# A change to a kernel

A Trainium2 kernel in Tile for eight cores. Each change is traced through the code before it is run; then its result is given, and at the end why.

## The inputs

From the reference program:

~~~python
kernel_name = 'mk_macaron_d2_jaxref_r8_62f761'
~~~

The reference program's inputs, by name, type and shape, before any split over the cores:

~~~text
L0_attn_x: bfloat16 [4, 512, 128]
L0_attn_qkv_w: bfloat16 [3072, 128]
L0_attn_out_w: bfloat16 [128, 1024]
L0_attn_bias_p: bfloat16 [16, 1, 1]
L0_attn_bias_a: bfloat16 [16, 1, 1]
L0_attn_rope_freqs: bfloat16 [32]
L0_ffn_gate_w: bfloat16 [32, 128]
L0_ffn_gate_b: bfloat16 [32]
L0_ffn_w1: bfloat16 [32, 129, 512]
L0_ffn_w2: bfloat16 [32, 513, 128]
L1_attn_Wq: bfloat16 [128, 128]
L1_attn_Wk: bfloat16 [128, 128]
L1_attn_Wv: bfloat16 [128, 128]
L1_attn_Wo: bfloat16 [128, 128]
L1_ffn_w_gate: bfloat16 [352, 128]
L1_ffn_w_up: bfloat16 [352, 128]
L1_ffn_w_down: bfloat16 [128, 352]
~~~

## The kernel

This version passes the check below. Parts that the changes do not touch are left out, as marked.

~~~python
import numpy as np
import concourse.bass as bass
from concourse.replica_groups import get_hbm_peer
from concourse import mybir
BF = mybir.dt.bfloat16
F32 = mybir.dt.float32
FR = mybir.dt.float32r
F16 = mybir.dt.float16
I32 = mybir.dt.int32
A = mybir.AluOpType
AF = mybir.ActivationFunctionType
AX = mybir.AxisListType
G = [list(range(8))]
EPS = 1e-5
MAGIC = 1.5 * 2.0**22
RTIE = 1.0 + 2.0**-21
def input_shard_spec():
    e8 = ("core_a", "core_b", "hbm")
    return {
        "L0_attn_x": (("core_a", "core_b"), None, None),
        "L0_attn_out_w": (None, "hbm"),
        "L0_attn_bias_p": ("hbm", None, None),
# ... lines 23 to 60 left out
def kernel(tc, ins, outs):
    nc = tc.nc
    out = outs[0]
    V, S, T, P = nc.vector, nc.scalar, nc.tensor, nc.gpsimd
# ... lines 65 to 72 left out
    with contextlib.ExitStack() as es:
        cp = es.enter_context(tc.sbuf_pool(name="const", bufs=1))
        wp = es.enter_context(tc.sbuf_pool(name="work", bufs=1))
        ps_sc = es.enter_context(tc.psum_pool(name="ps_sc", bufs=2))
        ps_acc = es.enter_context(tc.psum_pool(name="ps_acc", bufs=1))
        ps_mm = es.enter_context(tc.psum_pool(name="ps_mm", bufs=1))
        def ct(shape, dt, name):
            return cp.tile(shape, dt, name=name)
        mmc = [0]
        def mm_tile(name="mm", dt=F32, slot=None):
            if slot is None:
                slot = mmc[0] % 2
                mmc[0] += 1
            return ps_mm.tile([128, 512 if dt == F32 else 1024], dt, name=name, tag="mm%d" % slot)
        def act_tables(set_id, ap):
            S.add_instruction(
                mybir.InstLoadActFuncSet(
                    act_func_set_id=set_id, name=nc.get_next_instruction_name(),
                    ins=[S.lower_ap(ap)], outs=[S.lower_ap(ap)],
                )
            )
        ET = mybir.EngineType
        es.enter_context(tc.manual_schedule(engines={ET.PE, ET.Activation, ET.DVE, ET.Pool}))
        fillers = []
        def F(n=1):
            for _ in range(n):
                if fillers:
                    fillers.pop(0)()
        pos = ct([128, 512], F32, "pos")
        P.iota(pos[:], [[1, 512]], base=0, channel_multiplier=0, allow_small_or_imprecise_dtypes=True)
        dist = wp.tile([128, 896], F32, name="dist", tag="ee", bufs=3)
# ... lines 104 to 107 left out
        S.dma_start(out=cst[:], in_=cst_d.ap())
# ... lines 109 to 146 left out
        wv1 = ct([128, 64], BF, "wv1")
# ... lines 148 to 162 left out
        identb = ct([128, 128], BF, "identb")
# ... lines 164 to 171 left out
        hg6 = ct([1, 1], F32, "hg6")
# ... lines 173 to 179 left out
        cosT = ct([128, 512], F32, "cosT")
        sinT = ct([128, 512], F32, "sinT")
        Lt = wp.tile([128, 8, 896], F32, name="Lt", tag="lt")
        Et = wp.tile([128, 8, 512], F32, name="Et", tag="every")
        VH = ct([128, 4, 8, 128], FR, "VH")
        wT = ct([128, 3, 512], BF, "wT")
        wR = ct([128, 2, 512], BF, "wR")
        owT = ct([128, 4, 128], F32, "owT")
        ang = wp.tile([128, 512], F32, name="ang", tag="ta", bufs=2)
        nn = wp.tile([128, 512], F32, name="nn", tag="tb", bufs=2)
        RB = 1.5 * 2.0**23
        C1 = 6.28125
        C2 = float(2 * np.pi - C1)
        PI = 3.1415925
# ... lines 194 to 205 left out
        def R(n):
            for _ in range(n):
                if ropes:
                    ropes.pop(0)()
        def sines():
            act_tables(9, hg6[:])
            S.activation(cosT[:], nn[:], AF.Sin)
            S.activation(sinT[:], ang[:], AF.Sin)
            P.tensor_scalar(sinT[:], sinT[:], cst[:, 256:257], None, A.mult)
            act_tables(10, hg6[:])
        def bias_tables(h0, h1):
            for h in range(h0, h1):
                S.activation(Lt[:, h, :], dist[:], AF.Ln, scale=pac[:, 1, h : h + 1], bias=1.0)
        def bias_factors():
            for h in range(8):
                S.activation(Et[:, h, :], Lt[:, h, 256:768], AF.Exp, scale=pac[:, 2, h : h + 1])
        def w_transposes(j):
            ps = ps_sc.tile([128, 2048], BF, name="wtp", tag="sc")
# ... lines 224 to 239 left out
        def gram(j):
            gp = ps_sc.tile([128, 2, 512], F32, name="gram", tag="sc")[:, 0, :]
            for t in range(4):
                w_ = wT[:, j, t * 128 : t * 128 + 128]
                T.matmul(gp[:, t * 128 : t * 128 + 128], w_, w_, start=True, stop=True)
            gj = wp.tile([128, 512], F32, name="gj", tag="pt", bufs=4)
            S.activation(gj[:], gp, AF.Square, accum_out=gs[:, j : j + 1])
        def gram_flag():
            gp = ps_sc.tile([128, 2, 512], F32, name="gram", tag="sc")[:, 0, :]
            T.matmul(gp[:, 0:2], onesf[:], gs[:], start=True, stop=True)
            V.tensor_copy(g2[:], gp[:, 0:2])
            V.tensor_scalar(uns[:], g2[:, 0:1], g2[:, 1:2], float(30.0**4 / 2.0**16), A.mult, A.is_ge)
            V.tensor_copy(unsi[:], uns[:])
            V.tensor_scalar(safe8[:], uns[:], -0.125, 0.125, A.mult, A.add)
        def bias_params():
            V.tensor_scalar(pac[:, 0:2, :], pa[:], 0.01, None, A.max)
            V.tensor_scalar(pac[:, 2, :], pac[:, 0, :], -1.0, None, A.mult)
            V.tensor_scalar(pac[:, 0, :], pac[:, 0, :], -8.0, None, A.mult)
        x32 = ct([128, 4, 128], F32, "x32")
        V.tensor_copy(x32[:], xb[:])
        def layernorm(x, nt, xn):
            st = wp.tile([128, nt, 6], F32, name="lnst", tag="lnst")
            mv = wp.tile([128, nt, 2], F32, name="lnmv", tag="lnmv")
            for t in range(nt):
                V.bn_stats(st[:, t, :], x[:, t, :])
            for t in range(nt):
                V.bn_aggr(mv[:, t, :], st[:, t, :])
            rs = wp.tile([128, nt], F32, name="lnrs", tag="lnrs")
            S.activation(rs[:], mv[:, :, 1], AF.Ln, bias=epsc[:, 0:1])
            S.activation(rs[:], rs[:], AF.Exp, scale=-0.5)
            for t in range(nt):
                V.tensor_scalar(xn[:, t, :], x[:, t, :], mv[:, t, 0:1], rs[:, t : t + 1], A.subtract, A.mult)
        def transpose_split(xn, nt, xh, xl):
            ps = mm_tile("xT")
            for t in range(nt):
                T.transpose(ps[:, t * 128 : t * 128 + 128], xn[:, t, :], ident)
            S.copy(xh, ps[:, 0 : nt * 128])
            V.tensor_tensor(xl, ps[:, 0 : nt * 128], xh, A.subtract)
        def quant(x, nb, np_, dst, floor, tag, xn=None, c=None, n0=0):
            am = wp.tile([np_, nb], F32, name="qam", tag=tag + "am")
            V.tensor_reduce(am[:], x, AX.X, A.max, apply_absolute_value=True)
            yield
            sc = wp.tile([np_, nb], F32, name="qsc", tag=tag + "sc")
            V.tensor_scalar(sc[:], am[:], 1.0 / 6.0, floor, A.mult, A.max)
            yield
            rs = wp.tile([np_, nb], F32, name="qrs", tag=tag + "rs")
# ... lines 286 to 302 left out
        def B(n):
            for _ in range(n):
                next(bg[0], None)
        gwT = ct([128, 64], BF, "gwT")
        def prep_gate():
            ps = mm_tile("gwps", BF)
            T.transpose(ps[:, 0:32], gwb[:], identb[0:32, 0:32])
            V.tensor_copy(gwT[:].rearrange("p (l e) -> p l e", l=2), ps[:, 0:32].unsqueeze(1).to_broadcast([128, 2, 32]))
        def moe(xn, xh, xl, idx):
# ... lines 312 to 315 left out
            v8 = wp.tile([64, 8], F32, name="v8", tag="v8")
            V.max(v8[:], lg[0:64, :])
            nm = wp.tile([64, 1], F32, name="nm", tag="nm")
            V.tensor_scalar(nm[:], v8[:, 0:1], -1.0, None, A.mult)
            ex = wp.tile([64, 512], F32, name="ex", tag="ex")
            sm = wp.tile([64, 1], F32, name="sm", tag="sm")
            S.activation(ex[:], lg[0:64, :], AF.Exp, bias=nm[:, 0:1], accum_out=sm[:])
            mk = wp.tile([64, 512], F32, name="mk", tag="mk")
            V.tensor_scalar(mk[:], lg[0:64, :], v8[:, 7:8], None, A.is_ge)
            F()
            rs = wp.tile([64, 1], F32, name="mrs", tag="mrs")
            V.reciprocal(rs[:], sm[:])
            M = wp.tile([64, 512], F32, name="M", tag="M")
# ... lines 329 to 332 left out
            MT = wp.tile([128, 4, 32], F32, name="MT", tag="MT")
            V.tensor_copy(MT[:].rearrange("p t e -> p (t e)"), mt[:, 0:128])
            F()
            mg = mm_tile("mg")
            for t in range(4):
                T.matmul(mg[:, 0:32], xn[:, t, :], MT[:, t, :], start=(t == 0), stop=(t == 3))
            F()
            ms = wp.tile([128, 8, 4], F32, name="ms", tag="ms")
            V.tensor_copy(ms[:].rearrange("p a b -> p (a b)"), mg[:, 0:32])
            mr = wp.tile([128, 8, 4], F32, name="mr", tag="mr")
            with tc.collective(replica_groups=G, shared_outs=[mr[:]], sems=1, alternate_barrier_sems=True) as cc:
                inc = cc.remote_dma_broadcast_einops(mr[:], ms[:], remote_sem=cc.sems[0], rearrange="R P S F -> S P R F")
                F(2)
                hp = mm_tile("hp")
                for ec in range(16):
                    T.matmul(
                        hp[:, ec * 16 : ec * 16 + 16], b1sb[:, ec // 4, (ec % 4) * 128 : (ec % 4) * 128 + 128], onesz[:],
                        start=(ec == 0), stop=False, skip_group_check=True,
                    )
                cc.wait_inc(cc.sems[0], inc, acquire=[mr[:]])
            mhl = wp.tile([128, 4, 2, 8], F16, name="mhl", tag="mhl")
# ... lines 354 to 356 left out
            for ec in range(16):
                e, c = ec // 4, ec % 4
                T.matmul(
                    hp[:, ec * 16 : ec * 16 + 16], w1sb[:, e, c * 128 : c * 128 + 128],
                    mhl[:, e].rearrange("p a b -> p (a b)"), start=False, stop=(ec == 15), skip_group_check=True,
                )
            B(4)
            hs = wp.tile([128, 16, 8], F32, name="hs", tag="hs")
            V.tensor_reduce(hs[:], hp[:, 0:256].rearrange("p (a l r) -> p a r l", l=2, r=8), AX.X, A.add)
            hg = wp.tile([128, 16, 8], F32, name="hg", tag="hg")
            S.activation(hg[:], hs[:], AF.Gelu)
            act_tables(6, hg6[0:1, 0:1])
            B(2)
            hh = wp.tile([128, 16, 2, 8], F16, name="hh", tag="hh")
            V.tensor_copy(hh[:, :, 0, :], hg[:])
            V.tensor_tensor(hh[:, :, 1, :], hg[:], hh[:, :, 0, :], A.subtract)
            op = mm_tile("op")
            T.matmul(op[0:16, :], onesz[:], b2sb[:].rearrange("o e d -> o (e d)"), start=True, stop=False, skip_group_check=True)
            for e in range(4):
                for c in range(4):
                    T.matmul(
                        op[0:16, e * 128 : e * 128 + 128], hh[:, e * 4 + c].rearrange("p l r -> p (l r)"), w2sb[:, e, c, :],
                        start=False, stop=(e == 3 and c == 3), skip_group_check=True,
                    )
            osb = wp.tile([16, 512], F32, name="osb", tag="mk")
            V.tensor_copy(osb[:], op[0:16, :])
            oall = wp.tile([64, 128], F32, name="oall", tag="oall")
            with tc.collective(replica_groups=G, shared_outs=[oall[:]], sems=1, alternate_barrier_sems=True) as cc:
# ... lines 385 to 391 left out
                cc.wait_inc(cc.sems[0], inc, acquire=[oall[:]])
            return M, oall
        xn = ct([128, 4, 128], F32, "xn")
        xh = ct([128, 512], F16, "xh")
        xl = ct([128, 512], F16, "xl")
        layernorm(x32, 4, xn)
        bias_params()
        bias_tables(0, 2)
        R(1)
        prep_gate()
        transpose_split(xn, 4, xh[:], xl[:])
        wqp = ct([128, 2, 2, 128], BF, "wqp")
        wo1 = ct([128, 2, 128], F32, "wo1")
        maskb = ct([128, 128], BF, "maskb")
        grp8 = ct([128, 128], FR, "grp8")
        def attn1_weights():
            P.tensor_copy(maskb[:], cst[:, 128:256])
            P.tensor_copy(grp8[:], cst[:, 260:388])
            P.memset(wqp[:], 0.0)
            for j in range(2):
                for g in range(2):
                    for l in range(3):
                        P.tensor_copy(
                            wqp[:, j, g, :].rearrange("p (i f) -> p i f", f=32)[:, :, 8 * l : 8 * l + 8],
                            wq1[:, j, g * 32 : g * 32 + 32].rearrange("p (i f) -> p i f", f=8),
                        )
            P.tensor_copy(wo1[:], wo1b[:])
        def value_ones():
            for t in range(4):
                P.tensor_copy(VH[:, t, :, 64:128], onesf[:, 0:64].unsqueeze(1).to_broadcast([128, 8, 64]))
        fillers += [
            lambda: (bias_tables(2, 3), R(1)),
# ... lines 424 to 430 left out
        ]
        M, oall = moe(xn, xh[:], xl[:], 0)
        yp = mm_tile("yp")
        for t in range(4):
            T.matmul(yp[:, t * 128 : t * 128 + 128], M[:, t * 128 : t * 128 + 128], oall[:], start=True, stop=True)
        xf = x32[:].rearrange("p t d -> p (t d)")
        V.scalar_tensor_tensor(xf, yp[:], 0.5, xf, A.mult, A.add)
        layernorm(x32, 4, xn)
        transpose_split(xn, 4, xh[:], xl[:])
        VL = wp.tile([128, 4, 8, 64], FR, name="VL", tag="vl8")
        def project_v(t):
            vp = mm_tile("vp", slot=1)
            T.matmul(vp[:], xh[:, t * 128 : t * 128 + 128], wT[:, 2, :], start=True, stop=False)
            T.matmul(vp[:], xl[:, t * 128 : t * 128 + 128], wT[:, 2, :], start=False, stop=True)
            vv = vp[:].rearrange("p (h f) -> p h f", f=64)
            S.copy(VH[:, t, :, 0:64], vv)
            V.tensor_tensor(VL[:, t], vv, VH[:, t, :, 0:64].bitcast(F32), A.subtract)
        oT = wp.tile([128, 4, 512], F32, name="oT", tag="big8")
        halves = {}
        def project(pr, j, a, slot=0):
            w_, tab = ((wT, cosT), (wR, sinT))[a]
            p_ = mm_tile("qa", slot=slot)
            T.matmul(p_[:], w_[:, j, pr * 128 : pr * 128 + 128], xh[:], start=True, stop=True)
            t_ = wp.tile([128, 512], F32, name="ta", tag="ta", bufs=2)
            V.tensor_tensor(t_[:], p_[:], tab[:], A.mult)
            if a == 0:
                halves[0] = t_
                return None
            qr = wp.tile([128, 512], FR, name="qr%d" % j, tag="qr%d" % j, bufs=2)
            P.tensor_tensor(qr[:], halves[0][:], t_[:], A.add)
            return qr
        def attn0(true_max):
            yps = []
            rots = {}
            mrows = {}
            scs = {}
            def row_max(pr):
                q_, k_ = rots[pr]
                if True:
                    mrow = wp.tile([1, 2, 512], F32, name="mrow", tag="rc")
                    mcol = wp.tile([128, 2, 4], F32, name="mcol", tag="mcol")
                    for i in range(2):
                        for t in range(4):
                            sc = ps_sc.tile([128, 2, 512], F32, name="scm", tag="sc")
                            T.matmul(
                                sc[:, 0, :], q_[64 * i : 64 * i + 64, t * 128 : t * 128 + 128], k_[64 * i : 64 * i + 64, :],
                                start=True, stop=True, tile_position=(64 * i, 0),
                            )
                            zz = wp.tile([128, 2, 512], F32, name="zm", tag="ee", bufs=3)
# ... lines 480 to 482 left out
                            )
                            V.tensor_reduce(mcol[:, i, t : t + 1], zz[:, 0, :], AX.X, A.max, negate=True)
                            mp = mm_tile("mp", slot=0)
                            T.transpose(mp[0:1, 0:128], mcol[:, i, t : t + 1], ident)
                            V.tensor_copy(mrow[:, i, t * 128 : t * 128 + 128], mp[0:1, 0:128])
                mrows[pr] = mrow
            def scores(pr, kt):
                if kt == 0 and true_max:
                    row_max(pr)
                q_, k_ = rots[pr]
                sc = ps_sc.tile([128, 2, 512], F32, name="sc", tag="sc")
                for i in range(2):
                    T.matmul(
                        sc[:, i, :], k_[64 * i : 64 * i + 64, kt * 128 : kt * 128 + 128], q_[64 * i : 64 * i + 64, :],
                        start=True, stop=not true_max, tile_position=(64 * i, 0), skip_group_check=true_max,
                    )
                    if true_max:
                        T.matmul(sc[:, i, :], onesf[0:1, :], mrows[pr][:, i, :], start=False, stop=True, skip_group_check=True)
                scs[pr, kt] = sc
            def probs(pr, kt):
                sc = scs[pr, kt]
                zz = wp.tile([128, 2, 512], F32, name="zz", tag="ee", bufs=3)
                pt = wp.tile([128, 2, 512], FR, name="pt", tag="pt", bufs=4)
                if kt == 1 and not true_max:
                    S.activation(zz[:], sc[:], AF.Exp, scale=safe8[:, 0:1])
                    P.tensor_tensor(pt[:], zz[:], Et[:, 2 * pr : 2 * pr + 2, :], A.mult)
                else:
                    for i in range(2):
                        h = 2 * pr + i
                        V.scalar_tensor_tensor(
                            zz[:, i, :], Lt[:, h, 384 - 128 * kt : 896 - 128 * kt], pac[:, 0, h : h + 1], sc[:, i, :], A.mult, A.add
                        )
                    S.activation(pt[:], zz[:], AF.Exp, scale=0.125 if true_max else safe8[:, 0:1])
                return pt
            def values(pr, kt, pt, acc, first, last):
                for i in range(2):
                    h = 2 * pr + i
                    T.matmul(acc[:, i, :], VH[:, kt, h, :], pt[:, i, :], start=first, stop=False, skip_group_check=True)
                    T.matmul(acc[0:64, i, :], VL[:, kt, h, :], pt[:, i, :], start=False, stop=last, skip_group_check=True)
            rcs = {}
            def normalize(pr, acc):
                normalize_a(pr, acc)
                normalize_b(pr, acc)
            def normalize_a(pr, acc):
                rcs[pr] = rc = wp.tile([64, 2, 512], F32, name="rc", tag="rc")
                S.activation(rc[:], acc[64:128], AF.Ln)
                S.activation(rc[:], rc[:], AF.Exp, scale=-1.0)
            def normalize_b(pr, acc):
                rc = rcs[pr]
                for i in range(2):
                    V.tensor_tensor(oT[64 * i : 64 * i + 64, pr, :], acc[0:64, i, :], rc[:, i, :], A.mult)
            def out_proj(pr):
                if not yps:
                    yps.append(mm_tile("yo", slot=1))
                yp = yps[0]
                for t in range(4):
                    T.matmul(
                        yp[:, t * 128 : t * 128 + 128], oT[:, pr, t * 128 : t * 128 + 128], owT[:, pr, :],
                        start=(pr == 0 and t == 0), stop=(pr == 3), skip_group_check=True,
                    )
            rots[0] = [project(0, j, 0) or project(0, j, 1, 1) for j in range(2)]
            if true_max:
                units = [(pr, kt) for pr in range(4) for kt in range(4)]
                for pr in range(4):
                    acc = ps_acc.tile([128, 2, 512], F32, name="acc", tag="acc")
                    for kt in range(4):
                        scores(pr, kt)
                        values(pr, kt, probs(pr, kt), acc, kt == 0, kt == 3)
                    normalize(pr, acc)
                    out_proj(pr)
                    if pr < 3:
                        rots[pr + 1] = [project(pr + 1, j, 0) or project(pr + 1, j, 1) for j in range(2)]
            else:
                units = [(pr, kt) for pr in range(4) for kt in (1, 0, 2, 3)]
                parts = [(pr, j, a) for pr in range(1, 4) for j in range(2) for a in range(2)]
                def next_part():
                    if parts:
                        pr_, j_, a_ = parts.pop(0)
                        q_ = project(pr_, j_, a_)
                        if a_ == 1:
                            rots.setdefault(pr_, []).append(q_)
                scores(*units[0])
                scores(*units[1])
                pts = {}
                accs = {}
                for u in range(17):
                    pr = u // 4
                    if u < 16:
                        pts[u] = probs(*units[u])
                    if u % 4 == 2 and pr > 0:
                        normalize_b(pr - 1, accs[pr - 1])
                    if u < 16:
                        next_part()
                        if u < 2:
                            next_part()
                            project_v(2 * u)
                            project_v(2 * u + 1)
                        if u + 2 < 16:
                            scores(*units[u + 2])
                    w = u - 1
                    if w >= 0 and w % 4 > 0:
                        pw = w // 4
                        if w % 4 == 1:
                            accs[pw] = ps_acc.tile([128, 2, 512], F32, name="acc", tag="acc")
                        values(pw, units[w][1], pts[w], accs[pw], w % 4 == 1, w % 4 == 3)
                        if w % 4 == 2:
                            values(pw, 1, pts[4 * pw], accs[pw], False, False)
                    if u % 4 == 0 and 0 < u < 16:
                        normalize_a(pr - 1, accs[pr - 1])
                    if u % 4 == 3 and pr > 0:
                        out_proj(pr - 1)
                normalize(3, accs[3])
                out_proj(3)
            V.tensor_copy(ysb[:], yps[0][:])
        ysb = wp.tile([128, 512], F32, name="ysb", tag="ysb")
        attn0(False)
        flag = nc.values_load(unsi[0:1, 0:1], min_val=0, max_val=1)
        with tc.If(flag > 0):
            attn0(True)
        def pair_exchange(dst, src, during=None):
            with tc.collective(replica_groups=G, shared_outs=[dst], sems=1, alternate_barrier_sems=True) as cc:
                for arm in tc.SwitchCoreId([ET.Pool], n=128):
                    peer = get_hbm_peer(arm.pa)
                    cc.remote_dma(
                        dst, src, remote_sem=cc.sems[0], pid=peer.peer_pid, routing_id=peer.peer_routing_id,
                        dma_engine_mask=peer.peer_dma_mask,
                    )
                if during:
                    during()
                cc.wait_inc(cc.sems[0], 16, acquire=[dst])
        ypart = wp.tile([128, 512], F32, name="ypart", tag="every")
# ... lines 614 to 617 left out
        KI = (128, 128, 96)
        def blocks(ap):
            return ap.rearrange("p (b s) -> p b s", s=16)
        def prep_weights():
            wf = [wp.tile([128, 2, 512], F32, name="wf", tag="pt", bufs=4) for _ in range(3)]
            wa = wp.tile([128, 2, 512], F32, name="wa", tag="pt", bufs=4)
# ... lines 624 to 628 left out
            for j in range(2):
# ... lines 630 to 633 left out
                ps = ps_sc.tile([128, 2, 512], F32, name="wgp", tag="sc")[:, 0, :]
# ... lines 635 to 641 left out
            ps = ps_sc.tile([128, 2, 512], F32, name="wdp", tag="sc")[:, 0, :]
# ... lines 643 to 647 left out
        l1b = wp.tile([128, 7168], FR, name="l1b", tag="lt")
        V1 = l1b[:, 0:4096].rearrange("p (t h f) -> p t h f", t=4, f=128)
        grp = l1b[:, 4096:4608].rearrange("p (i f) -> p i f", f=128)
        def attn1_pads():
            zr = wp.tile([128, 512], F32, name="zr", tag="ee", bufs=3)
            P.memset(zr[:], 0.0)
            for i in range(8):
                P.tensor_copy(l1b[:, 512 * i : 512 * i + 512], zr[:])
            b_ = V1[:, 0, 0, 64:80]
            for t in range(4):
                d_ = bass.AP(
                    tensor=b_.tensor, offset=b_.offset + 1024 * t, ap=[list(b_.ap[0]), [512, 2], [144, 4], [1, 16]]
                )
                P.tensor_copy(d_, onesf[:].rearrange("p (g i f) -> p g i f", g=2, f=16))
# ... lines 662 to 666 left out
        B(2)
        transpose_split(xn, 4, xh[:], xl[:])
        M, oall = moe(xn, xh[:], xl[:], 1)
        xo = ct([128, 2, 128], F32, "xo")
        V.tensor_copy(xo[:], x32[:, bass.ds(half * 2, 2), :])
        Mo = ct([64, 256], F32, "Mo")
        V.tensor_copy(Mo[:], M[:, bass.ds(half * 256, 256)])
        yp = mm_tile("yp2")
        for t in range(2):
            T.matmul(yp[:, t * 128 : t * 128 + 128], Mo[:, t * 128 : t * 128 + 128], oall[:], start=True, stop=True)
# ... lines 677 to 681 left out
        def ffn_tile(t, yp):
            st = wp.tile([128, 6], F32, name="lnst", tag="lnst%d" % t)
            mv = wp.tile([128, 2], F32, name="lnmv", tag="lnmv%d" % t)
            rs = wp.tile([128, 1], F32, name="lnrs", tag="lnrs%d" % t)
            V.bn_stats(st[:], xo[:, t, :])
            yield
            V.bn_aggr(mv[:], st[:])
            S.activation(rs[:], mv[:, 1:2], AF.Ln, bias=epsc[:, 0:1])
            S.activation(rs[:], rs[:], AF.Exp, scale=-0.5)
            yield
            V.tensor_scalar(xno[:, t, :], xo[:, t, :], mv[:, 0:1], rs[:], A.subtract, A.mult)
            yield
            xw = wp.tile([128, 3, 128], F32, name="xw", tag="xw%d" % t)
            yield from quant(
                blocks(xno[:, t, :]), 8, 128, blocks(xw[:, 2, :]), 1e-12, "x%d" % t, blocks(xw[:, 0, :]), blocks(xw[:, 1, :])
            )
            xp = mm_tile("xqT", slot=t)
            T.transpose(xp[:, 0:128], xw[:, 2, :], ident)
            xqT = wp.tile([128, 128], F32, name="xqTs", tag="xqTs%d" % t)
            S.copy(xqT[:], xp[:, 0:128])
            yield
            gu = ps_sc.tile([128, 2, 512], F32, name="gu", tag="sc")
            for j in range(2):
                T.matmul(gu[:, j, 0:352], xqT[:], wguT[:, j, :], start=True, stop=True)
            yield
            th = wp.tile([128, 512], F32, name="th", tag="ta", bufs=2)
            S.activation(th[:, 0:352], gu[:, 0, 0:352], AF.Tanh, scale=0.5)
            yield
            a_ = wp.tile([128, 2, 512], F32, name="ffa", tag="pt", bufs=4)
            b_ = wp.tile([128, 2, 512], F32, name="ffb", tag="pt", bufs=4)
            h, hn, hc, hq = a_[:, 0, 0:352], a_[:, 1, 0:352], b_[:, 0, 0:352], b_[:, 1, 0:352]
            V.scalar_tensor_tensor(h, th[:, 0:352], 1.0, gu[:, 0, 0:352], A.add, A.mult)
            yield
            V.tensor_tensor(h, h, gu[:, 1, 0:352], A.mult)
            yield
            yield from quant(blocks(h), 22, 128, blocks(hq), 2e-12, "h%d" % t, blocks(hn), blocks(hc))
            hp = mm_tile("hqT", slot=t)
            for i in range(3):
                T.transpose(hp[0 : KI[i], i * 128 : i * 128 + 128], hq[:, i * 128 : i * 128 + KI[i]], ident)
            hqT = wp.tile([128, 512], F32, name="hqTs", tag="tb", bufs=2)
            S.copy(hqT[:, 0:256], hp[:, 0:256])
            S.copy(hqT[0:96, 256:384], hp[0:96, 256:384])
            yield
            for i in range(3):
                T.matmul(
                    yp[:, t * 128 : t * 128 + 128], hqT[0 : KI[i], i * 128 : i * 128 + 128], wdT[0 : KI[i], i, :],
                    start=(i == 0 and t == 0), stop=(i == 2), skip_group_check=True,
                )
            yield
            V.scalar_tensor_tensor(xo[:, t, :], yp[:, t * 128 : t * 128 + 128], 0.25, xo[:, t, :], A.mult, A.add)
            yield
        def ffn():
            act_tables(6, hg6[:])
            yp = ps_acc.tile([128, 2, 512], F32, name="ffy", tag="acc")[:, 0, :]
            tiles = [ffn_tile(t, yp) for t in range(2)]
            live = 2
            while live:
                live = 0
                for g_ in tiles:
                    live += next(g_, 0) is None
        ffn()
        act_tables(6, hg6[:])
        layernorm(xo, 2, xno)
        xhl = ct([128, 2, 256], F16, "xhl")
        transpose_split(xno, 2, xhl[:, 0, :], xhl[:, 1, :])
        xpart = wp.tile([128, 2, 256], F16, name="xpart", tag="every")
        def own_tokens():
            V.tensor_copy(xh[:, bass.ds(half * 256, 256)], xhl[:, 0, :])
            P.tensor_copy(xl[:, bass.ds(half * 256, 256)], xhl[:, 1, :])
        pair_exchange(xpart[:].rearrange("p l f -> p (l f)"), xhl[:].rearrange("p l f -> p (l f)"), own_tokens)
        V.tensor_copy(xh[:, bass.ds((1 - half) * 256, 256)], xpart[:, 0, :])
        S.copy(xl[:, bass.ds((1 - half) * 256, 256)], xpart[:, 1, :])
        yT = wp.tile([128, 2, 512], F32, name="yT", tag="vl8")
        qk1 = wp.tile([128, 2, 2, 512], FR, name="qk1", tag="big8")
        nmx = ct([128, 2, 2], F32, "nmx")
        un1 = ct([128, 2], F32, "un1")
        un2 = ct([128, 2], F32, "un2")
        safe1 = ct([128, 2], F32, "safe1")
        un1i = ct([128, 1], I32, "un1i")
        IR8 = float(1 / np.sqrt(8.0))
        vp = mm_tile("v1p", slot=1)
        pqs = []
        for g in range(2):
            pq = ps_sc.tile([128, 2, 512], F32, name="pq", tag="sc")
            for j in range(2):
                T.matmul(pq[:, j, :], wqp[:, j, g, :], xh[:], start=True, stop=False)
                T.matmul(pq[:, j, :], wqp[:, j, g, :], xl[:], start=False, stop=False)
                T.matmul(pq[:, j, :], augw[:, j, g, :], augp[:], start=False, stop=True)
            pqs.append(pq)
        for t in range(4):
            T.matmul(vp[:, t * 64 : t * 64 + 64], xh[:, t * 128 : t * 128 + 128], wv1[:], start=True, stop=False)
            T.matmul(vp[:, t * 64 : t * 64 + 64], xl[:, t * 128 : t * 128 + 128], wv1[:], start=False, stop=True)
        def v1_slots(g, l):
            b_ = V1[:, 0, 4 * g, 8 * l : 8 * l + 8]
            return bass.AP(tensor=b_.tensor, offset=b_.offset, ap=[list(b_.ap[0]), [1024, 4], [144, 4], [1, 8]])
        vsrc = [vp[:, 0:256].rearrange("p (t g i f) -> p t g i f", t=4, g=2, f=8)[:, :, g] for g in range(2)]
        sqs = []
        for g in range(2):
            hq_ = wp.tile([128, 2, 512], FR, name="hq_", tag="pt", bufs=4)
            S.copy(hq_[:], pqs[g][:])
            sq = wp.tile([128, 2, 512], FR, name="sq", tag="pt", bufs=4)
            S.activation(sq[:], hq_[:].bitcast(F32), AF.Square)
            sqs.append(sq)
            for j in range(2):
                V.scalar_tensor_tensor(
                    qk1[:, g, j, :], hq_[:, j, :].bitcast(F32), cst[:, 257 + j : 258 + j], pqs[g][:, j, :], A.mult, A.add
                )
        def norms(g):
            nr = ps_acc.tile([128, 2, 512], F32, name="nr", tag="acc")
            for j in range(2):
                T.matmul(nr[:, j, :], grp8[:], sqs[g][:, j, :], start=True, stop=True)
            return nr
        def unsafe(g, nr):
            V.tensor_reduce(nmx[:, g, :], nr[:], AX.X, A.max)
            V.tensor_tensor(un1[:, g : g + 1], nmx[:, g, 0:1], nmx[:, g, 1:2], A.mult)
            V.tensor_scalar(un1[:, g : g + 1], un1[:, g : g + 1], 8.0 * 60.0**2, None, A.is_ge)
            fp_ = mm_tile("fp", slot=0)
            T.matmul(fp_[:, 0:1], onesf[:], un1[:, g : g + 1], start=True, stop=True)
            V.tensor_scalar(safe1[:, g : g + 1], fp_[:, 0:1], 0.5, IR8, A.is_lt, A.mult)
            V.tensor_copy(un2[:, g : g + 1], fp_[:, 0:1])
        def values_in(g):
            S.copy(v1_slots(g, 0), vsrc[g])
            V.tensor_tensor(v1_slots(g, 1), vsrc[g], v1_slots(g, 0).bitcast(F32), A.subtract)
        def attn1(fast):
            zp = []
            units = [(g, kt, hp_) for g in range(2) for kt in range(4) for hp_ in range(2)]
            def scores(g, kt, hp_):
                q0 = kt * 128
                sc = ps_sc.tile([128, 2, 512], F32, name="sc1", tag="sc")
                for i2 in range(2):
                    i = hp_ * 2 + i2
                    T.matmul(
                        sc[:, i2, q0:512], qk1[32 * i : 32 * i + 32, g, 1, q0 : q0 + 128],
                        qk1[32 * i : 32 * i + 32, g, 0, q0:512], start=True, stop=False, tile_position=(32 * i, 0),
                        skip_group_check=True,
                    )
                for i2 in range(2):
                    T.matmul(sc[:, i2, q0 : q0 + 128], identb[:], maskb[:], start=False, stop=True, skip_group_check=True)
                return sc
            def values(aa, g, kt, hp_, p1):
                q0 = kt * 128
                for i2 in range(2):
                    i = hp_ * 2 + i2
                    T.matmul(
                        aa[:, g, q0:512], V1[:, kt, g * 4 + i, :], p1[:, i2, q0:512],
                        start=(kt == 0 and i == 0), stop=(kt == 3 and i == 3), skip_group_check=True,
                    )
            def normalize(g, aa):
                rc = wp.tile([64, 512], F32, name="rc1", tag="rc")
                S.activation(rc[:], aa[64:128, g, :], AF.Ln)
                S.activation(rc[:], rc[:], AF.Exp, scale=-1.0)
                V.tensor_tensor(yT[0:64, g, :], aa[0:64, g, :], rc[:], A.mult)
            def out_proj(g):
                if not zp:
                    zp.append(mm_tile("z1", slot=1))
                for t in range(4):
                    T.matmul(
                        zp[0][:, t * 128 : t * 128 + 128], yT[0:64, g, t * 128 : t * 128 + 128], wo1[0:64, g, :],
                        start=(g == 0 and t == 0), stop=(g == 1), skip_group_check=True,
                    )
            if fast:
                nrs = norms(0)
            sq_ = [scores(*units[0]), scores(*units[1])]
            if fast:
                unsafe(0, nrs)
                values_in(0)
                values_in(1)
            prev = None
            for u, (g, kt, hp_) in enumerate(units):
                q0 = kt * 128
                sc = sq_.pop(0)
                p1 = wp.tile([128, 2, 512], FR, name="p1", tag="ee", bufs=3)
                S.activation(p1[:, :, q0:512], sc[:, :, q0:512], AF.Exp, scale=safe1[:, g : g + 1] if fast else IR8)
                if u + 2 < 16:
                    sq_.append(scores(*units[u + 2]))
                if u == 0:
                    if fast:
                        nrs = norms(1)
                        unsafe(1, nrs)
                    aa = ps_acc.tile([128, 2, 512], F32, name="aa", tag="acc")
                if prev is not None:
                    values(*prev)
                if u == 9:
                    normalize(0, aa)
                if u == 12:
                    out_proj(0)
                prev = (aa, g, kt, hp_, p1)
            values(*prev)
            normalize(1, aa)
            out_proj(1)
            V.tensor_copy(zo[:].rearrange("p t d -> p (t d)"), zp[0][:, bass.ds((1 - half) * 256, 256)])
            S.copy(zw[:].rearrange("p t d -> p (t d)"), zp[0][:, bass.ds(half * 256, 256)])
        def subtract_max():
            mpad = wp.tile([128, 4, 128], F32, name="mpad", tag="ta", bufs=2)
            for g in range(2):
                V.memset(mpad[:], 0.0)
                for i in range(4):
                    for t in range(4):
                        n = t * 128 + 128
                        sc = ps_sc.tile([128, 2, 512], F32, name="scm", tag="sc")
                        T.matmul(
                            sc[:, 0, 0:n], qk1[32 * i : 32 * i + 32, g, 0, t * 128 : n], qk1[32 * i : 32 * i + 32, g, 1, 0:n],
                            start=True, stop=False, tile_position=(32 * i, 0), skip_group_check=True,
                        )
                        T.matmul(sc[:, 0, t * 128 : n], maskb[:], identb[:], start=False, stop=True, skip_group_check=True)
                        V.tensor_reduce(mpad[:, t, 32 * i + 27 : 32 * i + 28], sc[:, 0, 0:n], AX.X, A.max, negate=True)
                        V.tensor_copy(mpad[:, t, 32 * i + 28 : 32 * i + 29], mpad[:, t, 32 * i + 27 : 32 * i + 28])
                mp = mm_tile("mp", slot=0)
                for t in range(4):
                    T.transpose(mp[:, t * 128 : t * 128 + 128], mpad[:, t, :], ident)
                mh = wp.tile([128, 512], FR, name="mh", tag="tb", bufs=2)
                S.copy(mh[:], mp[:])
                ml = wp.tile([128, 512], FR, name="ml", tag="tb", bufs=2)
                V.scalar_tensor_tensor(ml[:], mh[:].bitcast(F32), cst[:, 259:260], mp[:], A.mult, A.add)
                V.tensor_tensor(qk1[:, g, 0, :], qk1[:, g, 0, :].bitcast(F32), ml[:].bitcast(F32), A.add)
        zo = wp.tile([128, 2, 128], F32, name="zo", tag="ex")
        zw = wp.tile([128, 2, 128], F32, name="zw", tag="mk")
# ... lines 899 to 902 left out
        with tc.If(flag1 > 0):
            subtract_max()
            attn1(False)
        zpart = wp.tile([128, 256], F32, name="zpart", tag="every")
        pair_exchange(
# ... lines 908 to 913 left out
        oall_ = wp.tile([128, 8, 256], BF, name="oall_", tag="every")
# ... lines 915 to 917 left out
        for b in range(4):
            eng = nc.sync if b % 2 == 0 else nc.scalar
            eng.dma_start(
                out=out[b].rearrange("(t p) d -> p t d", p=128),
# ... lines 922 to 924 left out
~~~

## The check

Each version is built for the chip and then run in the instruction-level simulator with its race detector on. The run must end, and the outputs must be finite and agree with the reference within bounds. A version can fail by a data race, a semaphore race, a deadlock, NaN or inf, wrong values, a read of memory that it has not written, or a refusal by the build. The simulator fills memory that was never written with NaN and refuses most reads of bytes that still belong to an earlier tile. Tile gives a tile its slot at its first write; tiles of one tag take their slots in the order in which the code first writes them, while other ready work may be reordered; a deadlock over slots is found when the kernel is built. The race detector takes semaphore waits and drains, with what follows from them, as order. Queue order serves between TensorE's matmuls and transposes, except in the row-tile case below; on another engine it does not order a compute instruction's write after an earlier compute instruction's read, whatever the distance. It also counts as data races, when nothing orders them, two engines on one PSUM bank and 32-partition quadrant, reads included; two matmuls from different row tiles of one tiling mode into one bank and quadrant; and two Pool instructions in which different Q7 cores both read or both write the same 16 partitions, the cores being counted from each operand's start partition. A wait on an engine's compute instruction covers its earlier compute instructions. Most reads of SBUF or PSUM bytes last written under another tensor's name are refused, padding included.

## Change 1, to the kernel above

~~~diff
--- before.py
+++ after.py
@@ -447,18 +447,22 @@
             V.tensor_tensor(VL[:, t], vv, VH[:, t, :, 0:64].bitcast(F32), A.subtract)
         oT = wp.tile([128, 4, 512], F32, name="oT", tag="big8")
         halves = {}
-        def project(pr, j, a, slot=0):
-            w_, tab = ((wT, cosT), (wR, sinT))[a]
+        def project_mm(pr, j, a, slot=0):
             p_ = mm_tile("qa", slot=slot)
-            T.matmul(p_[:], w_[:, j, pr * 128 : pr * 128 + 128], xh[:], start=True, stop=True)
+            T.matmul(p_[:], (wT, wR)[a][:, j, pr * 128 : pr * 128 + 128], xh[:], start=True, stop=True)
+            return p_
+        def project_rot(p_, j, a):
             t_ = wp.tile([128, 512], F32, name="ta", tag="ta", bufs=2)
-            V.tensor_tensor(t_[:], p_[:], tab[:], A.mult)
+            V.tensor_tensor(t_[:], p_[:], (cosT, sinT)[a][:], A.mult)
             if a == 0:
                 halves[0] = t_
                 return None
             qr = wp.tile([128, 512], FR, name="qr%d" % j, tag="qr%d" % j, bufs=2)
             P.tensor_tensor(qr[:], halves[0][:], t_[:], A.add)
             return qr
+        def project(pr, j):
+            project_rot(project_mm(pr, j, 0), j, 0)
+            return project_rot(project_mm(pr, j, 1), j, 1)
         def attn0(true_max):
             yps = []
             rots = {}
@@ -540,7 +544,7 @@
                         yp[:, t * 128 : t * 128 + 128], oT[:, pr, t * 128 : t * 128 + 128], owT[:, pr, :],
                         start=(pr == 0 and t == 0), stop=(pr == 3), skip_group_check=True,
                     )
-            rots[0] = [project(0, j, 0) or project(0, j, 1, 1) for j in range(2)]
+            rots[0] = [project(0, j) for j in range(2)]
             if true_max:
                 units = [(pr, kt) for pr in range(4) for kt in range(4)]
                 for pr in range(4):
@@ -551,34 +555,45 @@
                     normalize(pr, acc)
                     out_proj(pr)
                     if pr < 3:
-                        rots[pr + 1] = [project(pr + 1, j, 0) or project(pr + 1, j, 1) for j in range(2)]
+                        rots[pr + 1] = [project(pr + 1, j) for j in range(2)]
             else:
                 units = [(pr, kt) for pr in range(4) for kt in (1, 0, 2, 3)]
                 parts = [(pr, j, a) for pr in range(1, 4) for j in range(2) for a in range(2)]
-                def next_part():
-                    if parts:
-                        pr_, j_, a_ = parts.pop(0)
-                        q_ = project(pr_, j_, a_)
+                pmm = {}
+                def part_mm(k):
+                    if k < 12:
+                        pmm[k] = project_mm(*parts[k])
+                def part_rot(k):
+                    if k < 12:
+                        pr_, j_, a_ = parts[k]
+                        q_ = project_rot(pmm[k], j_, a_)
                         if a_ == 1:
                             rots.setdefault(pr_, []).append(q_)
+                part_mm(0)
+                part_rot(0)
+                part_mm(1)
+                part_rot(1)
                 scores(*units[0])
                 scores(*units[1])
+                part_mm(2)
+                project_v(0)
                 pts = {}
                 accs = {}
                 for u in range(17):
                     pr = u // 4
                     if u < 16:
                         pts[u] = probs(*units[u])
-                    if u % 4 == 2 and pr > 0:
+                    part_rot(u + 2)
+                    if u % 4 == 1 and pr > 0:
                         normalize_b(pr - 1, accs[pr - 1])
-                    if u < 16:
-                        next_part()
-                        if u < 2:
-                            next_part()
-                            project_v(2 * u)
-                            project_v(2 * u + 1)
-                        if u + 2 < 16:
-                            scores(*units[u + 2])
+                    if u + 2 < 16:
+                        if u == 2:
+                            part_mm(u + 3)
+                        scores(*units[u + 2])
+                    if u != 2:
+                        part_mm(u + 3)
+                    if u < 3:
+                        project_v((2, 1, 3)[u])
                     w = u - 1
                     if w >= 0 and w % 4 > 0:
                         pw = w // 4
@@ -589,7 +604,7 @@
                             values(pw, 1, pts[4 * pw], accs[pw], False, False)
                     if u % 4 == 0 and 0 < u < 16:
                         normalize_a(pr - 1, accs[pr - 1])
-                    if u % 4 == 3 and pr > 0:
+                    if u % 4 == 2 and pr > 0:
                         out_proj(pr - 1)
                 normalize(3, accs[3])
                 out_proj(3)
@@ -731,7 +746,6 @@
             V.scalar_tensor_tensor(xo[:, t, :], yp[:, t * 128 : t * 128 + 128], 0.25, xo[:, t, :], A.mult, A.add)
             yield
         def ffn():
-            act_tables(6, hg6[:])
             yp = ps_acc.tile([128, 2, 512], F32, name="ffy", tag="acc")[:, 0, :]
             tiles = [ffn_tile(t, yp) for t in range(2)]
             live = 2
@@ -759,7 +773,6 @@
         safe1 = ct([128, 2], F32, "safe1")
         un1i = ct([128, 1], I32, "un1i")
         IR8 = float(1 / np.sqrt(8.0))
-        vp = mm_tile("v1p", slot=1)
         pqs = []
         for g in range(2):
             pq = ps_sc.tile([128, 2, 512], F32, name="pq", tag="sc")
@@ -768,62 +781,73 @@
                 T.matmul(pq[:, j, :], wqp[:, j, g, :], xl[:], start=False, stop=False)
                 T.matmul(pq[:, j, :], augw[:, j, g, :], augp[:], start=False, stop=True)
             pqs.append(pq)
-        for t in range(4):
-            T.matmul(vp[:, t * 64 : t * 64 + 64], xh[:, t * 128 : t * 128 + 128], wv1[:], start=True, stop=False)
-            T.matmul(vp[:, t * 64 : t * 64 + 64], xl[:, t * 128 : t * 128 + 128], wv1[:], start=False, stop=True)
         def v1_slots(g, l):
             b_ = V1[:, 0, 4 * g, 8 * l : 8 * l + 8]
             return bass.AP(tensor=b_.tensor, offset=b_.offset, ap=[list(b_.ap[0]), [1024, 4], [144, 4], [1, 8]])
-        vsrc = [vp[:, 0:256].rearrange("p (t g i f) -> p t g i f", t=4, g=2, f=8)[:, :, g] for g in range(2)]
-        sqs = []
-        for g in range(2):
+        def split(g):
             hq_ = wp.tile([128, 2, 512], FR, name="hq_", tag="pt", bufs=4)
             S.copy(hq_[:], pqs[g][:])
             sq = wp.tile([128, 2, 512], FR, name="sq", tag="pt", bufs=4)
             S.activation(sq[:], hq_[:].bitcast(F32), AF.Square)
-            sqs.append(sq)
             for j in range(2):
                 V.scalar_tensor_tensor(
                     qk1[:, g, j, :], hq_[:, j, :].bitcast(F32), cst[:, 257 + j : 258 + j], pqs[g][:, j, :], A.mult, A.add
                 )
-        def norms(g):
-            nr = ps_acc.tile([128, 2, 512], F32, name="nr", tag="acc")
-            for j in range(2):
-                T.matmul(nr[:, j, :], grp8[:], sqs[g][:, j, :], start=True, stop=True)
-            return nr
-        def unsafe(g, nr):
-            V.tensor_reduce(nmx[:, g, :], nr[:], AX.X, A.max)
+            return sq
+        def norm_max(g, sq, nr, j0, j1):
+            for j in range(j0, j1):
+                T.matmul(nr[:, j - j0, :], grp8[:], sq[:, j, :], start=True, stop=True)
+            V.tensor_reduce(nmx[:, g, j0:j1], nr[:, 0 : j1 - j0, :], AX.X, A.max)
+        def unsafe_a(g):
             V.tensor_tensor(un1[:, g : g + 1], nmx[:, g, 0:1], nmx[:, g, 1:2], A.mult)
             V.tensor_scalar(un1[:, g : g + 1], un1[:, g : g + 1], 8.0 * 60.0**2, None, A.is_ge)
+        def unsafe_b(g):
             fp_ = mm_tile("fp", slot=0)
             T.matmul(fp_[:, 0:1], onesf[:], un1[:, g : g + 1], start=True, stop=True)
             V.tensor_scalar(safe1[:, g : g + 1], fp_[:, 0:1], 0.5, IR8, A.is_lt, A.mult)
             V.tensor_copy(un2[:, g : g + 1], fp_[:, 0:1])
+        sq0 = split(0)
+        nr0 = ps_acc.tile([128, 2, 512], F32, name="nr", tag="acc")
+        norm_max(0, sq0, nr0, 0, 2)
+        unsafe_a(0)
+        vp = mm_tile("v1p", slot=1)
+        for t in range(4):
+            T.matmul(vp[:, t * 64 : t * 64 + 64], xh[:, t * 128 : t * 128 + 128], wv1[:], start=True, stop=False)
+            T.matmul(vp[:, t * 64 : t * 64 + 64], xl[:, t * 128 : t * 128 + 128], wv1[:], start=False, stop=True)
+        vsrc = [vp[:, 0:256].rearrange("p (t g i f) -> p t g i f", t=4, g=2, f=8)[:, :, g] for g in range(2)]
         def values_in(g):
             S.copy(v1_slots(g, 0), vsrc[g])
             V.tensor_tensor(v1_slots(g, 1), vsrc[g], v1_slots(g, 0).bitcast(F32), A.subtract)
+        sq1 = split(1)
+        unsafe_b(0)
+        values_in(0)
+        values_in(1)
         def attn1(fast):
             zp = []
-            units = [(g, kt, hp_) for g in range(2) for kt in range(4) for hp_ in range(2)]
-            def scores(g, kt, hp_):
+            units = [(g, kt, hs) for g in range(2) for kt, hs in ((0, (0, 1)), (0, (2, 3)), (1, (0, 1)), (1, (2, 3)), (2, (0, 1, 2, 3)), (3, (0, 1, 2, 3)))]
+            def place(x, kt, hs, n):
+                if len(hs) == 2:
+                    return x[:, :, 0:n]
+                return x[:].rearrange("p a (b q) -> p (a b) q", b=2)[:, :, 0:n]
+            def scores(g, kt, hs):
                 q0 = kt * 128
+                n = 512 - q0
                 sc = ps_sc.tile([128, 2, 512], F32, name="sc1", tag="sc")
-                for i2 in range(2):
-                    i = hp_ * 2 + i2
+                pl = place(sc, kt, hs, n)
+                for a, i in enumerate(hs):
                     T.matmul(
-                        sc[:, i2, q0:512], qk1[32 * i : 32 * i + 32, g, 1, q0 : q0 + 128],
-                        qk1[32 * i : 32 * i + 32, g, 0, q0:512], start=True, stop=False, tile_position=(32 * i, 0),
-                        skip_group_check=True,
+                        pl[:, a, :], qk1[32 * i : 32 * i + 32, g, 1, q0 : q0 + 128],
+                        qk1[32 * i : 32 * i + 32, g, 0, q0:512], start=len(hs) == 2 or a % 2 == 0, stop=False,
+                        tile_position=(32 * i, 0), skip_group_check=True,
                     )
-                for i2 in range(2):
-                    T.matmul(sc[:, i2, q0 : q0 + 128], identb[:], maskb[:], start=False, stop=True, skip_group_check=True)
-                return sc
-            def values(aa, g, kt, hp_, p1):
+                for a in range(len(hs)):
+                    T.matmul(pl[:, a, 0:128], identb[:], maskb[:], start=False, stop=True, skip_group_check=True)
+                return pl
+            def values(aa, g, kt, hs, p1):
                 q0 = kt * 128
-                for i2 in range(2):
-                    i = hp_ * 2 + i2
+                for a, i in enumerate(hs):
                     T.matmul(
-                        aa[:, g, q0:512], V1[:, kt, g * 4 + i, :], p1[:, i2, q0:512],
+                        aa[:, g, q0:512], V1[:, kt, g * 4 + i, :], p1[:, a, :],
                         start=(kt == 0 and i == 0), stop=(kt == 3 and i == 3), skip_group_check=True,
                     )
             def normalize(g, aa):
@@ -839,33 +863,29 @@
                         zp[0][:, t * 128 : t * 128 + 128], yT[0:64, g, t * 128 : t * 128 + 128], wo1[0:64, g, :],
                         start=(g == 0 and t == 0), stop=(g == 1), skip_group_check=True,
                     )
-            if fast:
-                nrs = norms(0)
             sq_ = [scores(*units[0]), scores(*units[1])]
-            if fast:
-                unsafe(0, nrs)
-                values_in(0)
-                values_in(1)
+            aa = ps_acc.tile([128, 2, 512], F32, name="aa", tag="acc")
             prev = None
-            for u, (g, kt, hp_) in enumerate(units):
-                q0 = kt * 128
-                sc = sq_.pop(0)
-                p1 = wp.tile([128, 2, 512], FR, name="p1", tag="ee", bufs=3)
-                S.activation(p1[:, :, q0:512], sc[:, :, q0:512], AF.Exp, scale=safe1[:, g : g + 1] if fast else IR8)
-                if u + 2 < 16:
+            for u, (g, kt, hs) in enumerate(units):
+                n = 512 - kt * 128
+                pl = sq_.pop(0)
+                pt = wp.tile([128, 2, 512], FR, name="p1", tag="ee", bufs=3)
+                p1 = place(pt, kt, hs, n)
+                S.activation(p1, pl, AF.Exp, scale=safe1[:, g : g + 1] if fast else IR8)
+                if u + 2 < 12:
                     sq_.append(scores(*units[u + 2]))
-                if u == 0:
-                    if fast:
-                        nrs = norms(1)
-                        unsafe(1, nrs)
-                    aa = ps_acc.tile([128, 2, 512], F32, name="aa", tag="acc")
                 if prev is not None:
                     values(*prev)
-                if u == 9:
+                if fast and u in (0, 1):
+                    norm_max(1, sq1, mm_tile("nr1", slot=0)[:].unsqueeze(1), u, u + 1)
+                if fast and u == 2:
+                    unsafe_a(1)
+                    unsafe_b(1)
+                if u == 8:
                     normalize(0, aa)
-                if u == 12:
+                if u == 10:
                     out_proj(0)
-                prev = (aa, g, kt, hp_, p1)
+                prev = (aa, g, kt, hs, p1)
             values(*prev)
             normalize(1, aa)
             out_proj(1)
~~~

### Trace

1. The hunks in order.
 - `project` is split into `project_mm` (PSUM tag mm0 through `slot=0`) and `project_rot` (tags "ta", "qr0", "qr1"). A wrapper `project(pr, j)` joins them.
 - `rots[0]` and the true-max branch use the wrapper, all on slot 0.
 - The `attn0` fast loop changes. `part_mm(k)` runs ahead of `part_rot(k)`, `project_v` is spread out as 0, 2, 1, 3 on mm1, `normalize_b` moves to `u % 4 == 1`, and `out_proj` moves to `u % 4 == 2`.
 - `ffn` loses its leading `act_tables(6, ...)`.
 - `vp` (mm1) and its matmuls move later. `norms`/`unsafe` become `norm_max`, `unsafe_a`, `unsafe_b`. Group 0's check and `values_in` move out of `attn1`, and group 1's norms use mm0.
 - `attn1` goes from 16 units of two heads to 12. For kt 2 and 3, four heads share one `[128, 2, 512]` PSUM tile through `place`, and `start` becomes `len(hs) == 2 or a % 2 == 0`.
 - The `attn1` loop is renumbered: normalize at 8, out_proj at 10, `aa` taken before the loop.

2. `project` split: can two `qa` tiles be live in mm0, which appears to have one slot (`bufs=1`)? Fast order is mm0, rot0, mm1, rot1, scores 0 and 1, mm2. Trip u=0 does rot2, scores 2, mm3. Trip u=1 does rot3, scores 3, mm4. Trip u=2 does rot4, mm5, scores 4. Each `part_rot(k)` is traced before `part_mm(k+1)`, so the Vector multiply that frees the slot precedes the next matmul. On the last trips `k < 12` stops both functions: mm11 is at u=8 and rot11 at u=9. No cycle forms.

3. Do the rotated operands exist before `scores` needs them? Parts 0 to 3 belong to pr=1, and part 3 is rotated at u=1; `scores(units[4])` comes at u=2. Part 7 is rotated at u=5 and unit 8 is issued at u=6. Part 11 is rotated at u=9 and unit 12 is issued at u=10. Tag qr0 has two slots. The third tile (part 5, u=3) replaces pr=0's, last read by `scores(units[3])` at u=1. Part 9 at u=7 replaces pr=1's, last read at u=5. These hold.

4. `project_v`: are VH and VL written before `values` reads them? The kt order is 1, 0, 2, 3. At u=2, w=1 reads kt=0, projected before the loop. At u=3, w=2 reads kt=2 (projected at u=0) and then kt=1 (projected at u=1, via `(2, 1, 3)[1]`). At u=4, w=3 reads kt=3, projected at u=2. `project_v` precedes `values` within a trip. The left-out filler lines concern only the ones columns and predate the change.

5. Accumulator timing: `values` ends group 0 at u=4, and `normalize_a(0)` follows at the end of that trip. `normalize_b(0)` runs at u=5, before the new "acc" tile is first written at u=6 (w=5). `out_proj(0)` at u=6 reads `oT` written at u=5, and its mm1 tile follows the last `vp` of u=2. The middle trips 9/10 and 13/14 repeat this. Group 3 is finished after the loop by `normalize(3, ...)` and `out_proj(3)`. Closed.

6. `ffn` without the load: the next functions are Ln and Exp. The `moe` text has `act_tables(6, hg6[0:1, 0:1])` after its Gelu, so set 6 was already chosen. The later Exp work there does not print a change of set, though lines 677 to 681 are unseen. Nothing printed makes this fail.

7. Norm buffers: `nr0` takes "acc", is reduced by `norm_max(0, ...)`, and only then is `aa` written. `vp` takes mm1 and is read by `values_in` before `z1` takes it at u=10. `mm_tile("nr1", slot=0)[:].unsqueeze(1)` gives `[128, 1, 512]`. At u=0 and u=1 it fills `nmx[:, 1, 0:1]` and `nmx[:, 1, 1:2]`. `unsafe_b(1)` at u=2 writes `safe1[:, 1:2]`, first read at u=6. `hq_` and `sq` fill the four "pt" slots exactly, and `sq1` stays valid to u=1. No gap.

8. `place` for kt=0 and 1: n is 512 or 384, giving `x[:, :, 0:n]`. Head a=0 goes to bank 0 of the tile and a=1 to bank 1, each in its own bank, both with `start=True`. The activation reads exactly the columns written, and `values` reads the same part of p1. These units differ from the old ones only in the column origin.

9. `place` for kt=2: `hs = (0, 1, 2, 3)`, n=256, and the view is `"p a (b q) -> p (a b) q", b=2`, with q=256. One fp32 bank is 512 columns, so a=0 is bank 0 columns 0:256, a=1 is bank 0 columns 256:512, and a=2 and a=3 are the two halves of bank 1. For kt=3, n=128: a=1 takes columns 256:384 of bank 0, again the same bank as a=0.

10. Are the accumulate bits right there? a=0 has `start=True` and clears bank 0. a=1 has `start=False` on columns whose bits are now clear, so it overwrites, given that the writes land in order. The mask matmul then adds. The intended arithmetic is right, so wrong values are not the first concern.

11. Is that order actually given? The matmul for a=0 reads `qk1[0:32, ...]` with `tile_position=(0, 0)`. The next one, a=1, reads `qk1[32:64, ...]` with `tile_position=(32, 0)`. Both write all 128 partitions, hence all four quadrants, of bank 0. They are consecutive in `for a, i in enumerate(hs)`, with no mask matmul, read or wait between them. The Trainium skill's page "PSUM — Partial Sum Buffer" says different row tiles cannot access one bank at the same time, that software must synchronize them, and that two such writes into one bank and quadrant raise a collision. The check counts exactly this pair as a race, and queue order does not serve across row tiles of one tiling mode in one bank and quadrant. Disjoint columns do not help, since the rule goes by bank and quadrant. Heads 2 and 3 (row tiles 64 and 96) repeat it in bank 1.

12. Could anything order that pair indirectly? The tile's slot was released by the earlier Exp read, and that wait precedes a=0, so it orders both matmuls after the reader but not one after the other. Each operand slice of `qk1` was written long before. Tile gives two TensorE instructions queue order only. The old loop avoided the clash because `sc[:, i2, ...]` gave its two row tiles separate banks, and the other pair of heads used another tile. The suspicion stands.

13. Is it reached? `scores(*units[u + 2])` at u=2 issues unit 4, which is `(0, 2, (0, 1, 2, 3))`. The call `attn1(True)` falls in unseen lines 899 to 902, but `fast` and `safe1` serve only that call, and `attn1(False)` is printed. Units 4, 5, 10 and 11 each carry two such pairs.

14. Weighing: the schedule changes in `attn0`, the moved norms and the table load close on the printed lines. No operand is plainly illegal, and no slot cycle was found. The packed kt=2 and kt=3 scores put two row tiles into one bank and quadrant on every schedule, with no wait between. The forecast is a data race, met at unit 4 of `attn1`.

Verdict before the run: it fails with a data race (chance of passing: 6 in 100).

### Result

The version failed with a data race.

~~~text
concourse.bass_interp.WorkerRaceCondition: Worker process crashed during simulation: 1 (exit code 1), 2 (exit code 1), 3 (exit code 1), 4 (exit code 1), 5 (exit code 1), 6 (exit code 1), 7 (exit code 1), 8 (exit code 1)
Worker 1 raised bass_rust.PsumBankConflict: PSUM bank conflict (core 0): PE WRITE(sc1_2164) and the earlier PE WRITE(sc1_2164) both use PSUM bank 0, partitions 0-31, and nothing orders them: the earlier instruction is PE instruction #552 and engine PE is only synchronized with PE instructions through #542. PSUM collision: two Tensor Engine matmuls from different row tiles (stationary operands at SBUF partitions 0 and 32, tiling mode 32x128) write the same PSUM bank quadrant (partitions 0-127 and 0-127) without ordering. The PE array runs different row tiles of one tiling mode concurrently; on  [cut]
Prior Instruction I-2165 :  PE Matmult wait:S[Activation_88]>=115 out=[dt.float32@sc1_2164_set:[[1024, 128], [1, 256]]] in=[dt.float32r@qk1_2072_set+256:[[2048, 32], [1, 256]], dt.float32r@qk1_2072_set+768:[[2048, 32], [1, 128]]] start_tensor_calc=True stop_tensor_calc=False tile_size=(32, 128) tile_position=(0, 0)  layer=timed_kernel
Current Instruction I-2166 :  PE Matmult out=[dt.float32@sc1_2164_set+256:[[1024, 128], [1, 256]]] in=[dt.float32r@qk1_2072_set+65792:[[2048, 32], [1, 256]], dt.float32r@qk1_2072_set+66304:[[2048, 32], [1, 128]]] start_tensor_calc=False stop_tensor_calc=False tile_size=(32, 128) tile_position=(32, 0)  layer=timed_kernel
Prior Instruction Traceback:
File "kernel.py", line 919, in kernel
attn1(True)
File "kernel.py", line 876, in attn1
sq_.append(scores(*units[u + 2]))
File "kernel.py", line 838, in scores
T.matmul(
~~~

## Trying a fix

Step 11 found this. I-2165 (`tile_position=(0, 0)`) and I-2166 (`(32, 0)`) are a=0 and a=1 of unit 4; both write bank 0, at +0 and +256. PE #552 is the unordered writer. Each bank must hold one head; kt 2 and 3 of that head can share it.

~~~diff
--- before.py
+++ after.py
@@ -825,29 +825,23 @@
         def attn1(fast):
             zp = []
-            units = [(g, kt, hs) for g in range(2) for kt, hs in ((0, (0, 1)), (0, (2, 3)), (1, (0, 1)), (1, (2, 3)), (2, (0, 1, 2, 3)), (3, (0, 1, 2, 3)))]
-            def place(x, kt, hs, n):
-                if len(hs) == 2:
-                    return x[:, :, 0:n]
-                return x[:].rearrange("p a (b q) -> p (a b) q", b=2)[:, :, 0:n]
-            def scores(g, kt, hs):
-                q0 = kt * 128
-                n = 512 - q0
+            units = [(g, kts, hs) for g in range(2) for kts in ((0,), (1,), (2, 3)) for hs in ((0, 1), (2, 3))]
+            def spans(kts, hs):
+                return [(a, i, kt * 128, 256 * (kt - kts[0])) for a, i in enumerate(hs) for kt in kts]
+            def scores(g, kts, hs):
                 sc = ps_sc.tile([128, 2, 512], F32, name="sc1", tag="sc")
-                pl = place(sc, kt, hs, n)
-                for a, i in enumerate(hs):
+                for a, i, q0, o in spans(kts, hs):
                     T.matmul(
-                        pl[:, a, :], qk1[32 * i : 32 * i + 32, g, 1, q0 : q0 + 128],
-                        qk1[32 * i : 32 * i + 32, g, 0, q0:512], start=len(hs) == 2 or a % 2 == 0, stop=False,
+                        sc[:, a, o : o + 512 - q0], qk1[32 * i : 32 * i + 32, g, 1, q0 : q0 + 128],
+                        qk1[32 * i : 32 * i + 32, g, 0, q0:512], start=(o == 0), stop=False,
                         tile_position=(32 * i, 0), skip_group_check=True,
                     )
-                for a in range(len(hs)):
-                    T.matmul(pl[:, a, 0:128], identb[:], maskb[:], start=False, stop=True, skip_group_check=True)
-                return pl
-            def values(aa, g, kt, hs, p1):
-                q0 = kt * 128
-                for a, i in enumerate(hs):
+                for a, i, q0, o in spans(kts, hs):
+                    T.matmul(sc[:, a, o : o + 128], identb[:], maskb[:], start=False, stop=True, skip_group_check=True)
+                return sc
+            def values(aa, g, kts, hs, p1):
+                for a, i, q0, o in spans(kts, hs):
                     T.matmul(
-                        aa[:, g, q0:512], V1[:, kt, g * 4 + i, :], p1[:, a, :],
-                        start=(kt == 0 and i == 0), stop=(kt == 3 and i == 3), skip_group_check=True,
+                        aa[:, g, q0:512], V1[:, q0 // 128, g * 4 + i, :], p1[:, a, o : o + 512 - q0],
+                        start=(q0 == 0 and i == 0), stop=(q0 == 384 and i == 3), skip_group_check=True,
                     )
             def normalize(g, aa):
@@ -867,10 +861,9 @@
             aa = ps_acc.tile([128, 2, 512], F32, name="aa", tag="acc")
             prev = None
-            for u, (g, kt, hs) in enumerate(units):
-                n = 512 - kt * 128
-                pl = sq_.pop(0)
-                pt = wp.tile([128, 2, 512], FR, name="p1", tag="ee", bufs=3)
-                p1 = place(pt, kt, hs, n)
-                S.activation(p1, pl, AF.Exp, scale=safe1[:, g : g + 1] if fast else IR8)
+            for u, (g, kts, hs) in enumerate(units):
+                n = 384 if kts[0] else 512
+                sc = sq_.pop(0)
+                p1 = wp.tile([128, 2, 512], FR, name="p1", tag="ee", bufs=3)
+                S.activation(p1[:, :, 0:n], sc[:, :, 0:n], AF.Exp, scale=safe1[:, g : g + 1] if fast else IR8)
                 if u + 2 < 12:
                     sq_.append(scores(*units[u + 2]))
@@ -886,5 +879,5 @@
                 if u == 10:
                     out_proj(0)
-                prev = (aa, g, kt, hs, p1)
+                prev = (aa, g, kts, hs, p1)
             values(*prev)
             normalize(1, aa)
~~~

Each bank now receives scores from one row tile only, so queue order serves. kt 2 fills columns 0:256 and kt 3 fills 256:384, after the one `start=True` cleared the bank; the Exp reads just those 384. There are still 12 units, six per group, so the steps at 6, 8 and 10 keep their places and no buffer grows. The remaining risk is a later fault that the race hid. Chance of passing: 88 in 100.

The patched version passed the check.

The run confirms that one row tile per bank removes the conflict, and that nothing behind it fails in the simulator; the patched version was not run on a chip. It cures the fault without an added wait. The 12 units and two-bank tiles stay; only the four-head grouping by one kt is given up, for two heads carrying kt 2 and 3. No hunk was tested alone.

## Why change 1 failed

The deciding rule is in the message and on the Trainium skill's PSUM page: different row tiles of one tiling mode may not write one bank and quadrant unordered, disjoint columns included. Before the change, `sc[:, i2, q0:512]` gave each of a unit's two row tiles its own bank.

A chip would be harmed: the page reports error 1004 at four or more fp32 columns per matmul, and these write 256 at kt=2 and 128 at kt=3.

The trace in hindsight. Steps 9 to 11 decided it, and they hold; step 13 named the place, and the traceback confirms both `sq_.append(scores(*units[u + 2]))` and the call `attn1(True)` that the trace could not see.

Step 4's claim that the left-out filler lines concern only the ones columns has no support: the one printed entry of `fillers` calls `bias_tables` and `R`, and lines 424 to 430 are not shown. The outcome did not turn on it. Step 10's "given that the writes land in order" was a condition, which step 11 withdrew. Step 6 leaned on unseen lines 677 to 681. The patched version keeps the change's other moves, in `attn0`, `ffn` and the norms, and its pass settles the doubts about them for the simulator, on the branches that the run took; whether it took the two flagged branches, `attn0(True)` and `attn1(False)`, is not printed.

To carry over. When score matmuls from different row tiles are packed more densely into PSUM, compute the bank of each output: row tiles of one tiling mode with no wait or explicit drain between them need separate banks or quadrants, and disjoint columns do not separate them. Outputs of one row tile can share a bank.
